# A change to a kernel

A Trainium2 kernel in Tile for eight cores. Each change is traced through the code before it is run; then its result is given, and at the end why.

## The inputs

From the reference program:

~~~python
kernel_name = 'mk_adj_resnorm_d4_adj_r2_878009'
~~~

The reference program's inputs, by name, type and shape, before any split over the cores:

~~~text
x: bfloat16 [64, 128, 256]
adj: bfloat16 [64, 128, 128]
nodemask: bfloat16 [64, 128]
L0_gnn_W1: bfloat16 [512, 256]
L0_gnn_b1: bfloat16 [512]
L0_gnn_gamma: bfloat16 [512]
L0_gnn_beta: bfloat16 [512]
L0_gnn_W2: bfloat16 [256, 512]
L0_gnn_b2: bfloat16 [256]
L1_gnn_W: bfloat16 [256, 256]
L1_gnn_a: bfloat16 [512, 1]
L2_gnn_W: bfloat16 [256, 256]
L2_gnn_b: bfloat16 [256]
L3_gnn_Wqk: bfloat16 [256, 512]
L3_gnn_Wv: bfloat16 [256, 256]
~~~

## The kernel

This version passes the check below. Parts that the changes do not touch are left out, as marked.

~~~python
import random
from contextlib import ExitStack
import concourse.bass as bass
from concourse import mybir
from concourse.libnrt import PhysicalAddress, get_dma_mask_from_physical, logical_to_physical_core_id
_R = ("core_a", "core_b", "hbm")
EPS = 1e-5
NEG = -9e15
def input_shard_spec():
    return {
        "x": (_R, None, None),
        "adj": (_R, None, None),
        "nodemask": (_R, None),
    }
def cV(n, rate=1, ps=0, ptr=0, acc=0):
    return ((62 if ps else 66) + 60 * ptr + n / rate) / 0.96 + 65 * acc
def cS(n, ps=0, ptr=0, acc=0):
    return ((61 if ps else 112) + n) / 1.2 + 93 * (ptr + acc)
def cP(n):
    return 140 + 1.9 * n
def cT(cols, k):
    return cols * 0.52 + 3 * k
class PS:
    def __init__(self, shape, dt):
        self.shape, self.dt, self.t = shape, dt, None
    def __getitem__(self, i):
        return self.t[i]
class Op:
    __slots__ = ("alts", "r", "w", "deps", "succ", "bl", "npred", "t0", "t1", "eng", "fn", "ready", "bias", "idx", "need", "cand", "cost", "grp")
class Plan:
    def __init__(self):
        self.ops, self.wr, self.rd, self.bias, self.grp = [], {}, {}, 0.0, 0
        self.users = {}
    def op(self, r, w, **alts):
        o = Op()
        o.alts = list(alts.items())
        o.r, o.w = [self._k(k) for k in r], [self._k(k) for k in w]
        o.deps, o.succ, o.bias, o.idx, o.grp = set(), [], self.bias, len(self.ops), self.grp
        for t, s in o.r:
            for q, s2 in self.wr.get(id(t), ()):
                if s is None or s2 is None or s == s2:
                    o.deps.add(q)
            self.rd.setdefault(id(t), []).append((o, s))
        for t, s in o.w:
            for q, s2 in self.wr.get(id(t), []) + self.rd.get(id(t), []):
                if q is not o and (s is None or s2 is None or s == s2):
                    o.deps.add(q)
            self.wr.setdefault(id(t), []).append((o, s))
        for t in {id(t): t for t, _ in o.r + o.w}.values():
            if isinstance(t, PS):
                self.users.setdefault(id(t), []).append(o)
        self.ops.append(o)
        return o
    @staticmethod
    def _k(k):
        return k if isinstance(k, tuple) else (k, None)
    LAT = {"T": 195, "V": 145, "S": 110, "P": 100, "D": 2000, "N": 2300}
    COLD = 4500.0
    PRICE = {"V": 0.8, "S": 0.4, "P": 0.1}
    def link(self):
        for o in self.ops:
            for d in o.deps:
                d.succ.append(o)
            o.need = [t for t in {id(t): t for t, _ in o.r + o.w}.values() if isinstance(t, PS)]
            m = min(a[1][0] for a in o.alts)
            o.cand = [(e, c, fn, 0.0 if len(o.alts) == 1 else 0.5 * (c - m) + self.PRICE[e] * c) for e, (c, fn) in o.alts]
        for o in reversed(self.ops):
            c = min(a[1][0] for a in o.alts)
            o.bl = c + max((s.bl + self.LAT.get(o.alts[0][0], 0) for s in o.succ), default=0.0)
    def run(self, prio, slot, alloc=None, nbanks=8):
        LAT = self.LAT
        free = {}
        bank_free, busy = [0.0] * nbanks, [False] * nbanks
        bank_of, left = {}, {k: len(v) for k, v in self.users.items()}
        for o in self.ops:
            o.npred, o.ready = len(o.deps), 0.0
        avail = [o for o in self.ops if not o.npred]
        end, last, none = 0.0, {}, {}
        while avail:
            best = None
            fb = sorted(bank_free[i] for i in range(nbanks) if not busy[i])
            for o in avail:
                base = o.ready
                n = sum(id(t) not in bank_of for t in o.need)
                if n:
                    if len(fb) < n:
                        continue
                    base = max(base, fb[n - 1])
                pr = prio[o.idx]
                for e, c, fn, pen in o.cand:
                    s = max(base, free.get(e, 0.0))
                    for t in o.need:
                        for e2, t2 in last.get(id(t), none).items():
                            if e2 != e and t2 > s:
                                s = t2
                    key = ((s + pen) // slot, pr, o.idx)
                    if best is None or key < best[0]:
                        best = (key, o, e, c, fn, s)
            assert best is not None, "no PSUM bank"
            _, o, e, c, fn, s = best
            for t in o.need:
                if id(t) not in bank_of:
                    i = min((i for i in range(nbanks) if not busy[i]), key=lambda i: bank_free[i])
                    busy[i] = True
                    bank_of[id(t)] = i
                    if alloc:
                        t.t = alloc(t.shape, t.dt, i)
            t1 = s + (1.6 * c if e == "T" and s < self.COLD else c)
            free[e] = t1
            o.eng, o.cost = e, c
            end = max(end, t1)
            if alloc:
                fn()
            avail.remove(o)
            lat = LAT.get(e, 0)
            for q in o.succ:
                q.npred -= 1
                q.ready = max(q.ready, t1 if e == "T" == q.cand[0][0] else t1 + lat)
                if not q.npred:
                    avail.append(q)
            for t in o.need:
                last.setdefault(id(t), {})[e] = t1 + lat
                left[id(t)] -= 1
                if not left[id(t)]:
                    i = bank_of[id(t)]
                    busy[i] = False
                    bank_free[i] = t1 + lat
        return end
    def search(self, tries):
        rnd = random.Random(1)
        best = None
        for sg in (0.0, 1500.0, 3000.0, 4500.0, 6000.0, 9000.0):
            pr = [sg * o.bias - o.bl for o in self.ops]
            for sl in (1.0, 100.0, 250.0):
                t = self.run(pr, sl)
                if best is None or t < best[0]:
                    best = (t, pr, sl)
        groups = sorted({o.grp for o in self.ops})
        first = best[0]
        for k in range(tries):
            t, pr, sl = best
            new = list(pr)
            if k % 2:
                for o in rnd.sample(self.ops, 1 + rnd.randrange(12)):
                    new[o.idx] += rnd.gauss(0.0, 3000.0)
            else:
                for g in rnd.sample(groups, 1 + rnd.randrange(2)):
                    d = rnd.gauss(0.0, 2500.0)
                    for o in self.ops:
                        if o.grp == g:
                            new[o.idx] += d
            if rnd.random() < 0.1:
                sl = rnd.choice((1.0, 50.0, 100.0, 200.0, 300.0))
            t2 = self.run(new, sl)
            if t2 <= t:
                best = (t2, new, sl)
        print("schedule", round(first), round(best[0]), best[2])
        return best
def kernel(tc, ins, outs):
    nc = tc.nc
    f32, bf = mybir.dt.float32, mybir.dt.bfloat16
    A = mybir.AluOpType
    F = mybir.ActivationFunctionType
    X = mybir.AxisListType.X
    V, S, P, T = nc.vector, nc.scalar, nc.gpsimd, nc.tensor
    out = outs[0]
    NG = 8
    SIZES = [2, 2, 2, 2]
    NB = len(SIZES)
    OFF = [sum(SIZES[:b]) for b in range(NB)]
    G0 = SIZES[0]
    pl = Plan()
    op = pl.op
    with ExitStack() as st:
        sb = st.enter_context(tc.tile_pool(name="sb", bufs=1))
        pp = st.enter_context(tc.tile_pool(name="pp", bufs=1, space=bass.MemoryType.PSUM))
        def tl(shape, dt, name):
            return sb.tile(shape, dt, name=name, tag=name)
        def ps(shape, dt=f32):
            return PS(shape, dt)
        def alloc(shape, dt, i):
            return pp.tile(shape, dt, name=f"ps{i}", tag=f"ps{i}")
        adj0 = tl([128, G0, 128], bf, "adj0")
        adjr = tl([128, NG - G0, 128], bf, "adjr")
        x0 = tl([128, G0, 256], bf, "x0")
        xr = tl([128, NG - G0, 256], bf, "xr")
        w1n = tl([128, 4, 256], bf, "w1n")
        w2n = tl([128, 2, 512], bf, "w2n")
        smA = tl([12, 128], bf, "smA")
        smB = tl([12, 128], bf, "smB")
        b2r = tl([1, 256], bf, "b2r")
        bgz = tl([max(SIZES), max(SIZES), 256], bf, "bgz")
        wg1 = tl([128, 2, 256], bf, "wg1")
        wg2 = tl([128, 2, 256], bf, "wg2")
        wqk = tl([128, 2, 512], bf, "wqk")
        wv = tl([128, 2, 256], bf, "wv")
        def load(eng, t0, dst, src, key=None):
            q = {nc.sync: "D", nc.scalar: "S", P: "P"}[eng]
            eng.dma_start(out=dst, in_=src)
            return t0
        def ready(key, t):
            o = op([], [key], D0=(t, lambda: None))
            return o
        def arrives(t, *tiles):
            for x_ in tiles:
                o = op([], [x_], **{f"L{len(pl.ops)}": (t, lambda: None)})
        idf = tl([128, 128], f32, "idf")
        idb = tl([128, 128], bf, "idb")
        id2 = tl([128, 128], bf, "id2")
        ones = tl([128, 128], bf, "ones")
# ... lines 211 to 214 left out
        warm = tl([128, 1], f32, "warm")
        wsrc = tl([128, 256], bf, "wsrc")
        rbz = [tl([128, SIZES[b], SIZES[b]], bf, f"rbz{b}") for b in range(NB)]
        vec = lambda n: ins[n].rearrange("(c p) -> c p", p=128)
        with tc.manual_schedule():
            V.memset(wsrc[:], 0.0)
            V.memset(warm[:], 0.0)
            V.memset(idf[:], 0.0)
# ... lines 223 to 243 left out
            P.dma_start(out=b2r[:], in_=ins["L0_gnn_b2"][:].unsqueeze(0))
            for g in range(max(SIZES)):
                P.dma_start(out=bgz[g:g + 1, g, :], in_=ins["L2_gnn_b"][:].unsqueeze(0))
            V.memset(ones[:], 1.0)
            V.memset(c512[:], 1.0 / 512)
            V.memset(cn[:], -1.0 / 256)
            for z in rbz:
                V.memset(z[:], 0.0)
            V.tensor_copy(out=idb[:], in_=idf[:])
        arrives(2350, adj0)
        arrives(3050, x0)
        arrives(4200, w1n)
        arrives(3300, smA)
        arrives(6500, smB)
        arrives(5300, adjr)
        arrives(6150, w2n)
        arrives(7400, xr)
        arrives(5000, b2r)
        arrives(6500, bgz)
        arrives(7800, wg1)
        arrives(8200, wg2)
        arrives(9000, wqk)
        arrives(9400, wv)
        arrives(450, wsrc)
        arrives(1700, idf, idb, ones, nhalf, cn, c512)
        op([idf], [id2], V=(cV(128, 2), lambda: V.tensor_scalar(out=id2[:], in0=idf[:], scalar1=2.0, scalar2=None, op0=A.mult)))
        def f():
            for k in range(2):
                V.tensor_scalar(out=cm[:, k, k * 128:(k + 1) * 128], in0=idf[:], scalar1=1.0 / 256, scalar2=None, op0=A.subtract)
        arrives(2300, (cm, "z"))
        op([idf, (cm, "z")], [(cm, "f")], V=(290, f))
        pwu = ps([128, 256])
        for i in range(18):
            op([wsrc], [(pwu, i)], T=(cT(256, 1), lambda: T.matmul(pwu[:], wsrc[:, 0:128], wsrc[:], start=True, stop=True)))
        smT = tl([128, 24], f32, "smT")
        for i, sm_ in enumerate((smA, smB)):
            p = ps([128, 12], bf)
            op([sm_, idb], [p], T=(60, lambda p=p, sm_=sm_: T.transpose(p[:], sm_[:], idb[:12, :12])))
            op([p], [(smT, i)], V=(cV(12, 1, 1), lambda p=p, i=i: V.tensor_copy(out=smT[:, 12 * i:12 * i + 12], in_=p[:])))
        B1, MK, GA, BE, AA = 0, 4, 12, 16, 20
        def col(i, n):
            return smT[:, i:i + n]
        def bc(ap, n):
            return ap.unsqueeze(2).to_broadcast([128, ap.shape[1], n])
        def adj_g(b, g):
            return adj0[:, g, :] if b == 0 else adjr[:, OFF[b] - G0 + g, :]
        def adj_b(b):
            return adj0[:] if b == 0 else adjr[:, OFF[b] - G0:OFF[b] - G0 + SIZES[b], :]
        def x_g(b, g):
            return x0[:, g, :] if b == 0 else xr[:, OFF[b] - G0 + g, :]
        def x_b(b):
            return x0[:] if b == 0 else xr[:, OFF[b] - G0:OFF[b] - G0 + SIZES[b], :]
        def evac(dst, dkey, src, skey, n, rate=1, r=()):
            op([skey, *r], [dkey], S=(cS(n, 1), lambda: S.copy(out=dst(), in_=src())),
               V=(cV(n, rate, 1), lambda: V.tensor_copy(out=dst(), in_=src())))
        def scaled(G, dst, src, dkey, pairs, n, r=()):
            dt_, st_, sc_ = dst, src, pairs
            def onP():
                P.tensor_tensor(out=dt_(), in0=st_(), in1=bc(sc_(), n), op=A.mult)
            def onV():
                for g in range(G):
                    V.tensor_scalar(out=dt_()[:, g, :], in0=st_()[:, g, :], scalar1=sc_()[:, g:g + 1], scalar2=None, op0=A.mult)
            op(list(r), [dkey], P=(cP(G * n), onP), V=(G * cV(n, 4, 0, 1), onV))
        AD = [dict() for _ in range(NB)]
        D = [dict() for _ in range(NB)]
        W = {}
        def adj_prep(b):
            G = SIZES[b]
            N = G * 128
            src = adj0 if b == 0 else adjr
            pT = ps([128, G, 128], bf)
            def f():
                for g in range(G):
                    T.transpose(pT[:, g, :], adj_g(b, g), idb[:])
            op([src, idb], [pT], T=(cT(N, G), f))
            adjT = tl([128, G, 128], bf, f"adjT{b}")
            HT = tl([128, G, 128], bf, f"HT{b}")
            H = tl([128, G, 128], bf, f"H{b}")
            wc = tl([128, G], bf, f"wc{b}")
            op([pT], [wc], V=(cV(G, 1, 1), lambda: V.tensor_copy(out=wc[:], in_=pT[:, :, 0])))
            op([pT], [HT], V=(cV(N, 2, 1), lambda: V.tensor_scalar(out=HT[:], in0=pT[:], scalar1=0.0, scalar2=None, op0=A.not_equal)))
            evac(lambda: adjT[:], adjT, lambda: pT[:], pT, N, 2)
            op([src], [H], V=(cV(N, 4), lambda: V.tensor_scalar(out=H[:], in0=adj_b(b), scalar1=0.0, scalar2=None, op0=A.not_equal)))
            pc = ps([128, 2, G])
            def f():
                for g in range(G):
                    T.matmul(pc[:, 0, g:g + 1], H[:, g, :], ones[:, 0:1], start=True, stop=True)
                    T.matmul(pc[:, 1, g:g + 1], HT[:, g, :], wc[:, g:g + 1], start=True, stop=True)
            op([H, HT, wc, ones], [pc], T=(46 * G, f))
            mx = tl([128, 2, G], f32, f"mx{b}")
            rc = tl([128, 2, G], f32, f"rc{b}")
            Dn = tl([128, G], f32, f"Dn{b}")
            op([pc], [mx], V=(cV(4, 1, 1), lambda: V.tensor_scalar(out=mx[:], in0=pc[:], scalar1=1.2e-38, scalar2=None, op0=A.max)))
            op([mx], [rc], V=(cV(16), lambda: V.reciprocal(out=rc[:], in_=mx[:])))
            op([pc, rc], [Dn], V=(cV(4, 1, 1), lambda: V.scalar_tensor_tensor(
                out=Dn[:], in0=pc[:, 1, :], scalar=0.0, in1=rc[:, 1, :], op0=A.is_gt, op1=A.mult)))
            HBT = tl([128, G, 128], bf, f"HBT{b}")
            HD = tl([128, G, 128], bf, f"HD{b}")
            scaled(G, lambda: HBT[:], lambda: HT[:], HBT, lambda: rc[:, 0, :], 128, [HT, rc])
            scaled(G, lambda: HD[:], lambda: H[:], HD, lambda: Dn[:], 128, [H, Dn])
            pH = ps([128, G, 128], bf)
            def f():
                for g in range(G):
                    T.transpose(pH[:, g, :], HD[:, g, :], idb[:])
            op([HD, idb], [pH], T=(cT(N, G), f))
            HDT = tl([128, G, 128], bf, f"HDT{b}")
            evac(lambda: HDT[:], HDT, lambda: pH[:], pH, N, 2)
            pP = ps([128, G, 128])
            def f():
                for g in range(G):
                    T.matmul(pP[:, g, :], HBT[:, g, :], HDT[:, g, :], start=True, stop=True)
            op([HBT, HDT], [pP], T=(cT(N, G), f))
            PT = tl([128, G, 128], bf, f"PT{b}")
            evac(lambda: PT[:], PT, lambda: pP[:], pP, N)
            AD[b].update(adjT=adjT, HT=HT, PT=PT)
        def adj_prep2(b):
            G = SIZES[b]
            N = G * 128
            d = AD[b]
            adjT, HT = d["adjT"], d["HT"]
            idg = idb[:].unsqueeze(1).to_broadcast([128, G, 128])
            nm = tl([128, G, 128], bf, f"nm{b}")
            AT = tl([128, G, 128], bf, f"AT{b}")
            op([adjT], [nm], V=(cV(N, 4), lambda: V.tensor_scalar(out=nm[:], in0=adjT[:], scalar1=0.5, scalar2=NEG, op0=A.is_le, op1=A.mult)))
            op([HT, idb], [AT], V=(cV(N, 2), lambda: V.tensor_tensor(out=AT[:], in0=HT[:], in1=idg, op=A.max)))
            pd = ps([128, G])
            def f():
                for g in range(G):
                    T.matmul(pd[:, g:g + 1], AT[:, g, :], ones[:, 0:1], start=True, stop=True)
            op([AT, ones], [pd], T=(23 * G, f))
            deg = tl([128, G], f32, f"deg{b}")
            dinv = tl([128, G], f32, f"dinv{b}")
            sqd = tl([128, G], f32, f"sqd{b}")
            evac(lambda: deg[:], deg, lambda: pd[:], pd, G)
            op([deg, nhalf], [dinv], P=(700, lambda: P.tensor_tensor(out=dinv[:], in0=deg[:], in1=nhalf[:, 0:G], op=A.pow)))
            op([deg, dinv], [sqd], V=(cV(G), lambda: V.tensor_tensor(out=sqd[:], in0=deg[:], in1=dinv[:], op=A.mult)))
            ATd = tl([128, G, 128], bf, f"ATd{b}")
            scaled(G, lambda: ATd[:], lambda: AT[:], ATd, lambda: dinv[:], 128, [AT, dinv])
            pt = ps([G, 128])
            op([sqd, idf], [pt], T=(131, lambda: T.transpose(pt[:], sqd[:], idf[:])))
            sqT = tl([G, 128], bf, f"sqT{b}")
            evac(lambda: sqT[:], sqT, lambda: pt[:], pt, 128)
            d.update(nm=nm, dinv=dinv, ATd=ATd, sqT=sqT)
        def prep_L0a():
            w1T = tl([128, 2, 512], bf, "w1T")
            for k in range(2):
                p = ps([128, 512], bf)
                def f(p=p, k=k):
                    for c in range(4):
                        T.transpose(p[:, c * 128:(c + 1) * 128], w1n[:, c, k * 128:(k + 1) * 128], idb[:])
                op([w1n, idb], [p], T=(cT(512, 4), f))
                evac(lambda k=k: w1T[:, k, :], (w1T, k), lambda p=p: p[:], p, 512, 2)
            W["w1T"] = w1T
        def prep_L0b():
            w2T = tl([128, 4, 256], bf, "w2T")
            for h in range(2):
                p = ps([128, 2, 256], bf)
                def f(p=p, h=h):
                    for i in range(2):
                        for k in range(2):
                            T.transpose(p[:, i, k * 128:(k + 1) * 128], w2n[:, k, (2 * h + i) * 128:(2 * h + i + 1) * 128], idb[:])
                op([w2n, idb], [p], T=(cT(512, 4), f))
                evac(lambda h=h: w2T[:, 2 * h:2 * h + 2, :], (w2T, h), lambda p=p: p[:], p, 512, 2)
            gb2 = tl([128, 4, 2], bf, "gb2")
# ... lines 408 to 410 left out
            def f():
                for k in range(2):
                    for c in range(4):
                        T.matmul(pcl[:, k, :], w2T[:, c, k * 128:(k + 1) * 128], gb2[:, c, :], start=(c == 0), stop=(c == 3))
# ... lines 415 to 418 left out
            def onP():
                P.tensor_tensor(out=dg[:].rearrange("p k j c -> p (k j) c"), in0=idb[:].unsqueeze(1).to_broadcast([128, 4, 128]),
                                in1=bc(wcl[:].rearrange("p k j -> p (k j)"), 128), op=A.mult)
            def onV():
                for k in range(2):
                    for j in range(2):
                        V.tensor_scalar(out=dg[:, k, j, :], in0=idb[:], scalar1=wcl[:, k, j:j + 1], scalar2=None, op0=A.mult)
            op([wcl, idb], [dg], V=(4 * cV(128, 4, 0, 1), onV), P=(cP(512), onP))
            pm = ps([128, 2, 256])
            def f():
                for j in range(2):
                    for k in range(2):
                        T.matmul(pm[:, j, k * 128:(k + 1) * 128], ones[:], dg[:, k, j, :], start=True, stop=True)
            op([dg, ones], [pm], T=(cT(512, 4), f))
            w2x = tl([128, 4, 256], bf, "w2x")
            bwB = tl([128, 256], bf, "bwB")
# ... lines 435 to 437 left out
            for c in range(4):
                op([w2T, smT, wm], [(w2x, c)], V=(cV(256, 1, 0, 1), lambda c=c: V.scalar_tensor_tensor(
                    out=w2x[:, c, :], in0=w2T[:, c, :], scalar=col(GA + c, 1), in1=wm[:], op0=A.mult, op1=A.subtract)))
            W.update(w2x=w2x, bwB=bwB)
        def prep_L1():
            p = ps([128, 2, 256], bf)
            def f(p=p):
                for o_ in range(2):
                    for k in range(2):
                        T.transpose(p[:, o_, k * 128:(k + 1) * 128], wg1[:, k, o_ * 128:(o_ + 1) * 128], idb[:])
            op([wg1, idb], [p], T=(cT(512, 4), f))
            wgT = tl([128, 2, 256], bf, "wgT")
            evac(lambda: wgT[:], wgT, lambda p=p: p[:], p, 512, 2)
# ... lines 451 to 453 left out
            def f():
                for k in range(2):
                    for j in range(2):
                        for o_ in range(2):
                            T.matmul(p2[:, k, j:j + 1], wgT[:, o_, k * 128:(k + 1) * 128], ab[:, 2 * j + o_:2 * j + o_ + 1],
                                     start=(o_ == 0), stop=(o_ == 1))
            op([wgT, ab], [p2], T=(185, f))
            wa = tl([128, 4], f32, "wa")
# ... lines 462 to 468 left out
        def prep_L3():
# ... lines 470 to 472 left out
                def f(p=p, h=h):
                    for i in range(2):
                        c = 2 * h + i
                        for k in range(2):
                            T.matmul(p[:, i, :], wqk[:, k, c * 128:(c + 1) * 128], cm[:, k, :], start=(k == 0), stop=(k == 1))
# ... lines 478 to 480 left out
            def f():
                for k in range(2):
                    for c in range(2):
                        T.matmul(pm[:, k, :], wqT[:, c, k * 128:(k + 1) * 128], wqT[:, 2 + c, :], start=(c == 0), stop=(c == 1))
            op([wqT], [pm], T=(cT(1024, 4), f))
            M = tl([128, 2, 256], bf, "M")
            op([pm], [M], S=(cS(512, 1), lambda: S.mul(out=M[:], in_=pm[:], mul=1.0 / 16)),
               V=(cV(512, 1, 1), lambda: V.tensor_scalar(out=M[:], in0=pm[:], scalar1=1.0 / 16, scalar2=None, op0=A.mult)))
            pt = ps([128, 2, 256])
            def f():
                for o_ in range(2):
                    for k in range(2):
                        T.matmul(pt[:, o_, :], wv[:, k, o_ * 128:(o_ + 1) * 128], cm[:, k, :], start=(k == 0), stop=(k == 1))
# ... lines 494 to 497 left out
            def f():
                for k in range(2):
                    for o_ in range(2):
                        T.matmul(pv[:, k, :], wvT[:, o_, k * 128:(k + 1) * 128], cm[:, o_, :], start=(o_ == 0), stop=(o_ == 1))
# ... lines 502 to 505 left out
        def ln_stats(b, tag, src, skey, psum):
            G = SIZES[b]
            N = G * 128
            stt = tl([128, G, 6], f32, f"st_{tag}{b}")
            mv = tl([128, G, 2], f32, f"mv_{tag}{b}")
            for g in range(G):
                op([skey(g)], [(stt, g)], V=(cV(256, 1, psum), lambda g=g: V.bn_stats(out=stt[:, g, :], in_=src(g))))
            for g in range(G):
                op([(stt, g)], [(mv, g)], V=(75, lambda g=g: V.bn_aggr(out=mv[:, g, :], in_=stt[:, g, :])))
            return mv
        def rstd_of(b, tag, var, key):
            G = SIZES[b]
            N = G * 128
            r = tl([128, G], f32, f"r_{tag}{b}")
            ve = tl([128, G], f32, f"ve_{tag}{b}")
            op([key], [ve], V=(cV(G), lambda: V.tensor_scalar(out=ve[:], in0=var(), scalar1=EPS, scalar2=None, op0=A.add)),
               P=(170, lambda: P.tensor_scalar(out=ve[:], in0=var(), scalar1=EPS, scalar2=None, op0=A.add)))
            op([ve, nhalf], [r], P=(670, lambda: P.tensor_tensor(out=r[:], in0=ve[:], in1=nhalf[:, 0:G], op=A.pow)))
            return r
        def transposed(b, tag, x):
            G = SIZES[b]
            N = G * 128
            p = ps([128, 2, G, 128], bf)
            for g in range(G):
                def f(g=g):
                    for k in range(2):
                        T.transpose(p[:, k, g, :], x[:, g, k * 128:(k + 1) * 128], idb[:])
                op([(x, g), idb], [(p, g)], T=(cT(256, 2), f))
            xT = tl([128, 2, N], bf, f"xT_{tag}{b}")
            evac(lambda: xT[:], xT, lambda: p[:].rearrange("p k g n -> p k (g n)"), p, 2 * N, 2)
            return xT
        def L0(b):
            G = SIZES[b]
            N = G * 128
            d, ad = D[b], AD[b]
            PT = ad["PT"]
# ... lines 542 to 544 left out
            def f():
                for k in range(2):
                    for g in range(G):
                        T.matmul(p1[:, k, g, :], x_g(b, g)[:, k * 128:(k + 1) * 128], PT[:, g, :], start=True, stop=True)
# ... lines 549 to 552 left out
            for h in range(2):
# ... lines 554 to 556 left out
                    def f(p=p, c=c, i=i):
                        for k in range(2):
                            T.matmul(p[:, i, :], w1T[:, k, c * 128:(c + 1) * 128], t1[:, k, :], start=(k == 0), stop=(k == 1))
                    op([w1T, t1], [(p, i)], T=(cT(2 * N, 2), f))
                for i in range(2):
                    c = 2 * h + i
                    op([(p, i), (smT, 0)], [(rT, c)],
                       S=(cS(N, 1, 1), lambda p=p, c=c, i=i: S.activation(out=rT[:, c, :], in_=p[:, i, :], func=F.Relu, bias=col(B1 + c, 1))),
                       V=(cV(N, 1, 1, 1), lambda p=p, c=c, i=i: V.tensor_scalar(
                           out=rT[:, c, :], in0=p[:, i, :], scalar1=col(B1 + c, 1), scalar2=0.0, op0=A.add, op1=A.max)))
            rq = tl([128, 4, N], bf, f"rq{b}")
            for h in range(2):
                hs = slice(2 * h, 2 * h + 2)
                op([(rT, 2 * h), (rT, 2 * h + 1)], [(rq, h)],
                   P=(cP(2 * N), lambda hs=hs: P.tensor_tensor(out=rq[:, hs, :], in0=rT[:, hs, :], in1=rT[:, hs, :], op=A.mult)),
                   V=(cV(2 * N, 2), lambda hs=hs: V.tensor_tensor(out=rq[:, hs, :], in0=rT[:, hs, :], in1=rT[:, hs, :], op=A.mult)),
                   S=(cS(2 * N), lambda hs=hs: S.activation(out=rq[:, hs, :], in_=rT[:, hs, :], func=F.Square)))
            pe = ps([128, 2, G])
            def f():
                for g in range(G):
                    for i, q in ((0, rT), (1, rq)):
                        for c in range(4):
                            T.matmul(pe[:, i, g:g + 1], q[:, c, g * 128:(g + 1) * 128], c512[:, 0:1], start=(c == 0), stop=(c == 3))
# ... lines 580 to 584 left out
            op([hm], [m2], P=(150, lambda: P.tensor_tensor(out=m2[:], in0=hm[:, 0, :], in1=hm[:, 0, :], op=A.mult)),
               V=(cV(G), lambda: V.tensor_tensor(out=m2[:], in0=hm[:, 0, :], in1=hm[:, 0, :], op=A.mult)))
            op([hm, m2], [hv], P=(150, lambda: P.tensor_tensor(out=hv[:], in0=hm[:, 1, :], in1=m2[:], op=A.subtract)),
               V=(cV(G), lambda: V.tensor_tensor(out=hv[:], in0=hm[:, 1, :], in1=m2[:], op=A.subtract)))
# ... lines 589 to 591 left out
                    def f(g=g, h=h):
                        for c in (2 * h, 2 * h + 1):
                            T.matmul(qs[:, g, :], rT[:, c, g * 128:(g + 1) * 128], w2x[:, c, :], start=(c == 0), stop=(c == 3))
# ... lines 595 to 597 left out
            for g in range(G):
                op([(qs, g), rh], [(v, g)],
                   S=(cS(256, 1, 1), lambda g=g: S.activation(out=v[:, g, :], in_=qs[:, g, :], func=F.Copy, scale=rh[:, g:g + 1])),
                   V=(cV(256, 1, 1, 1), lambda g=g: V.tensor_scalar(
                       out=v[:, g, :], in0=qs[:, g, :], scalar1=rh[:, g:g + 1], scalar2=None, op0=A.mult)))
            y = ps([128, G, 256])
            for g in range(G):
                def f(g=g):
                    T.matmul(y[:, g, :], PT[:, g, :], bwB[:], start=True, stop=False)
                    T.matmul(y[:, g, :], id2[:], x_g(b, g), start=False, stop=False)
                    T.matmul(y[:, g, :], ones[0:1, :], b2r[:], start=False, stop=False)
                    T.matmul(y[:, g, :], PT[:, g, :], v[:, g, :], start=False, stop=True)
                op([PT, bwB, xk, b2r, ones, id2, (v, g)], [(y, g)], T=(cT(1024, 4), f))
            mv = ln_stats(b, "l0", lambda g: y[:, g, :], lambda g: (y, g), 1)
            r = rstd_of(b, "l0", lambda: mv[:, :, 1], mv)
            nmr = tl([128, G], f32, f"nmr{b}")
            op([mv, r], [nmr], V=(cV(G), lambda: V.scalar_tensor_tensor(out=nmr[:], in0=mv[:, :, 0], scalar=-1.0, in1=r[:], op0=A.mult, op1=A.mult)))
            x1 = tl([128, G, 256], bf, f"x1{b}")
            for g in range(G):
                op([(y, g), mv, r, nmr], [(x1, g)],
                   S=(cS(256, 1, 2), lambda g=g: S.activation(
                       out=x1[:, g, :], in_=y[:, g, :], func=F.Identity, scale=r[:, g:g + 1], bias=nmr[:, g:g + 1])),
                   V=(cV(256, 1, 1, 2), lambda g=g: V.tensor_scalar(
                       out=x1[:, g, :], in0=y[:, g, :], scalar1=mv[:, g, 0:1], scalar2=r[:, g:g + 1], op0=A.subtract, op1=A.mult)))
            d["x1"] = x1
        def L1(b):
            G = SIZES[b]
            N = G * 128
            d, ad = D[b], AD[b]
            x1, war, nm = d["x1"], W["war"], ad["nm"]
            xT = transposed(b, "1", x1)
            p = ps([128, G, 128])
            def f():
                pf = p[:].rearrange("p a b -> p (a b)")
                for k in range(2):
                    T.matmul(pf, war[:, k, 0, :], xT[:, k, :], start=(k == 0), stop=False)
                T.matmul(pf, idb[:], nm[:].rearrange("p a b -> p (a b)"), start=False, stop=False)
                for g in range(G):
                    for k in range(2):
                        T.matmul(p[:, g, :], xT[:, k, g * 128:(g + 1) * 128], war[:, k, 1, :], start=False,
                                 stop=(g == G - 1 and k == 1))
            op([war, xT, nm, idb], [p], T=(cT(3 * N + 4 * 128, 7), f))
            sc = tl([128, G, 128], f32, f"sc{b}")
            e = tl([128, G, 128], f32, f"e{b}")
            op([p], [sc], S=(cS(N, 1), lambda: S.mul(out=sc[:], in_=p[:], mul=0.2)))
            op([p, sc], [e], V=(cV(N, 1, 1), lambda: V.tensor_tensor(out=e[:], in0=p[:], in1=sc[:], op=A.max)))
            mxn = tl([128, G], f32, f"mxn{b}")
            op([p], [mxn], V=(cV(N, 1, 1), lambda: V.tensor_reduce(out=mxn[:], in_=p[:], axis=X, op=A.max, negate=True)))
            nmx = tl([128, G], f32, f"nmx{b}")
            op([mxn], [nmx], V=(cV(G), lambda: V.scalar_tensor_tensor(
# ... lines 648 to 657 left out
            for g in range(G):
                def f(g=g):
                    for k in range(2):
                        T.matmul(pw[:, g, :], xT[:, k, g * 128:(g + 1) * 128], wg1[:, k, :], start=(k == 0), stop=(k == 1))
                op([xT, wg1], [(pw, g)], T=(cT(2 * 256, 2), f))
            for g in range(G):
                op([(pw, g), rs], [(wh, g)],
                   S=(cS(256, 1, 1), lambda g=g: S.activation(out=wh[:, g, :], in_=pw[:, g, :], func=F.Copy, scale=rs[:, g:g + 1])),
                   V=(cV(256, 1, 1, 1), lambda g=g: V.tensor_scalar(
                       out=wh[:, g, :], in0=pw[:, g, :], scalar1=rs[:, g:g + 1], scalar2=None, op0=A.mult)))
            ph = ps([128, G, 256])
            for g in range(G):
                op([(at, g), (wh, g)], [(ph, g)], T=(cT(256, 1), lambda g=g: T.matmul(ph[:, g, :], at[:, g, :], wh[:, g, :], start=True, stop=True)))
            ex = tl([128, G, 256], bf, f"ex{b}")
            mn = tl([128, G, 256], bf, f"mn{b}")
            em = tl([128, G, 256], bf, f"em{b}")
            t = tl([128, G, 256], bf, f"t1r{b}")
            op([ph], [ex], S=(cS(512, 1), lambda: S.activation(out=ex[:], in_=ph[:], func=F.Exp)))
            op([ex], [mn], V=(cV(512, 4), lambda: V.tensor_scalar(out=mn[:], in0=ex[:], scalar1=1.0, scalar2=-1.0, op0=A.min, op1=A.add)))
            op([mn, x1], [em], V=(cV(512, 2), lambda: V.tensor_tensor(out=em[:], in0=mn[:], in1=x1[:], op=A.add)),
               P=(cP(512), lambda: P.tensor_tensor(out=em[:], in0=mn[:], in1=x1[:], op=A.add)))
            op([ph, em], [t], V=(cV(512, 1, 1), lambda: V.scalar_tensor_tensor(
                out=t[:], in0=ph[:], scalar=0.0, in1=em[:], op0=A.max, op1=A.add)))
            mv = ln_stats(b, "l1", lambda g: t[:, g, :], lambda g: t, 0)
            r = rstd_of(b, "l1", lambda: mv[:, :, 1], mv)
            x2 = tl([128, G, 256], bf, f"x2{b}")
            for g in range(G):
                op([t, mv, r], [(x2, g)], V=(cV(256, 4, 0, 2), lambda g=g: V.tensor_scalar(
                    out=x2[:, g, :], in0=t[:, g, :], scalar1=mv[:, g, 0:1], scalar2=r[:, g:g + 1], op0=A.subtract, op1=A.mult)))
            d["x2"] = x2
        def L2(b):
            G = SIZES[b]
            N = G * 128
            d, ad = D[b], AD[b]
            x2, ATd, sqT, dinv = d["x2"], ad["ATd"], ad["sqT"], ad["dinv"]
            p2 = ps([128, 2, G, 128])
            for g in range(G):
                def f(g=g):
                    for k in range(2):
                        T.matmul(p2[:, k, g, :], x2[:, g, k * 128:(k + 1) * 128], ATd[:, g, :], start=True, stop=True)
                op([(x2, g), ATd], [(p2, g)], T=(cT(256, 2), f))
            t2 = tl([128, 2, N], bf, f"t2{b}")
            evac(lambda: t2[:], t2, lambda: p2[:].rearrange("p k g n -> p k (g n)"), p2, 512)
            pa = ps([128, G, 256])
            th = tl([128, G, 256], bf, f"th{b}")
            t3 = tl([128, G, 256], bf, f"t3{b}")
            for g in range(G):
                def f(g=g):
                    T.matmul(pa[:, g, :], sqT[:], bgz[0:G, g, :], start=True, stop=False)
                    for k in range(2):
                        T.matmul(pa[:, g, :], t2[:, k, g * 128:(g + 1) * 128], wg2[:, k, :], start=False, stop=(k == 1))
                op([sqT, bgz, t2, wg2], [(pa, g)], T=(cT(768, 3), f))
            for g in range(G):
                op([(pa, g), dinv], [(th, g)], S=(cS(256, 1, 1), lambda g=g: S.activation(
                    out=th[:, g, :], in_=pa[:, g, :], func=F.Tanh, scale=dinv[:, g:g + 1])))
            op([th, x2], [t3], V=(cV(512, 2), lambda: V.tensor_tensor(out=t3[:], in0=th[:], in1=x2[:], op=A.add)),
               P=(cP(512), lambda: P.tensor_tensor(out=t3[:], in0=th[:], in1=x2[:], op=A.add)))
            d.update(t3=t3)
        oT = [tl([128, SIZES[b], 256], bf, f"o{b}") for b in range(NB)]
        OUT = object()
# ... lines 718 to 720 left out
        def L3(b):
            G = SIZES[b]
            N = G * 128
            d, ad = D[b], AD[b]
            t3, adjT = d["t3"], ad["adjT"]
            M, wvc = W["M"], W["wvc"]
            rm = tl([128, G], f32, f"rm{b}")
            ve = tl([128, G], f32, f"ve{b}")
            xT = transposed(b, "3", t3)
            nm3 = tl([128, G], f32, f"nm3{b}")
            sq = tl([128, G, 256], bf, f"sq{b}")
            r3 = tl([128, G], f32, f"r3{b}")
            v3 = tl([128, G], f32, f"v3{b}")
            if b == NB - 1:
                mv3 = ln_stats(b, "l2", lambda g: t3[:, g, :], lambda g: t3, 0)
                op([mv3], [nm3], V=(cV(G), lambda: V.tensor_scalar(out=nm3[:], in0=mv3[:, :, 0], scalar1=-1.0, scalar2=None, op0=A.mult)))
                def f():
                    P.tensor_scalar(out=v3[:], in0=mv3[:, :, 1], scalar1=EPS, scalar2=None, op0=A.add)
                    P.tensor_tensor(out=r3[:], in0=v3[:], in1=nhalf[:, 0:G], op=A.pow)
                op([mv3, nhalf], [r3, v3], P=(900, f))
            else:
                pm = ps([128, G])
                def f():
                    for g in range(G):
                        for k in range(2):
                            T.matmul(pm[:, g:g + 1], xT[:, k, g * 128:(g + 1) * 128], cn[:, 0:1], start=(k == 0), stop=(k == 1))
                op([xT, cn], [pm], T=(46 * G, f))
                evac(lambda: nm3[:], nm3, lambda: pm[:], pm, G)
                vs3 = tl([128, G], f32, f"vs3{b}")
                for g in range(G):
                    op([t3, nm3], [(sq, g), (vs3, g)], S=(cS(256, 0, 1, 1), lambda g=g: S.activation(
                        out=sq[:, g, :], in_=t3[:, g, :], func=F.Square, bias=nm3[:, g:g + 1], accum_out=vs3[:, g:g + 1])),
                       V=(cV(256, 1, 0, 1, 1), lambda g=g: V.scalar_tensor_tensor(
                           out=sq[:, g, :], in0=t3[:, g, :], scalar=nm3[:, g:g + 1], in1=t3[:, g, :], op0=A.add, op1=A.mult,
                           accum_out=vs3[:, g:g + 1])))
                def f():
                    P.tensor_scalar(out=v3[:], in0=vs3[:], scalar1=1.0 / 256, scalar2=EPS, op0=A.mult, op1=A.add)
                    P.tensor_tensor(out=r3[:], in0=v3[:], in1=nhalf[:, 0:G], op=A.pow)
                op([vs3, nhalf], [r3, v3], P=(900, f))
# ... lines 760 to 768 left out
            else:
                op([v3, mv3], [ve], V=(cV(G), lambda: V.scalar_tensor_tensor(
                    out=ve[:], in0=v3[:], scalar=EPS, in1=mv3[:, :, 1], op0=A.mult, op1=A.add)))
            pq = ps([128, 2, N])
            for k in range(2):
                def f(k=k):
                    for j in range(2):
                        T.matmul(pq[:, k, :], M[:, j, k * 128:(k + 1) * 128], xT[:, j, :], start=(j == 0), stop=(j == 1))
                op([M, xT], [(pq, k)], T=(cT(2 * N, 2), f))
            qT = tl([128, 2, N], bf, f"qT{b}")
            evac(lambda: qT[:], qT, lambda: pq[:], pq, 512)
            pg = ps([128, G, 128])
            def f():
                for g in range(G):
                    for k in range(2):
                        T.matmul(pg[:, g, :], xT[:, k, g * 128:(g + 1) * 128], qT[:, k, g * 128:(g + 1) * 128],
                                 start=(k == 0), stop=(k == 1))
            op([xT, qT], [pg], T=(cT(512, 4), f))
            pr = tl([128, G, 128], bf, f"pr{b}")
            op([pg, adjT], [pr], V=(cV(N, 1, 1), lambda: V.tensor_tensor(out=pr[:], in0=pg[:], in1=adjT[:], op=A.mult)))
            pw = ps([G, 128])
            def f():
                for g in range(G):
                    T.matmul(pw[:], rbz[b][:, g, :], pr[:, g, :], start=(g == 0), stop=(g == G - 1))
            op([pr, rbz[b]], [pw], T=(cT(N, G), f))
            w = tl([G, 128], f32, f"w{b}")
            op([pw, rmT], [w], V=(cV(128, 1, 1), lambda: V.tensor_tensor(out=w[:], in0=pw[:], in1=rmT[:], op=A.mult)))
            mxn = tl([G, 1], f32, f"wmx{b}")
            op([w], [mxn], V=(cV(128), lambda: V.tensor_reduce(out=mxn[:], in_=w[:], axis=X, op=A.max, negate=True)))
            we = tl([G, 128], f32, f"we{b}")
            ws = tl([G, 1], f32, f"ws{b}")
# ... lines 800 to 804 left out
            pa = ps([128, G])
            op([we, wn], [pa], T=(110, lambda: T.matmul(pa[:], we[:], wn[:], start=True, stop=True)))
            u = tl([128, G, 256], bf, f"u{b}")
            pv = ps([128, G, 256])
            for g in range(G):
                def f(g=g):
                    for k in range(2):
                        T.matmul(pv[:, g, :], xT[:, k, g * 128:(g + 1) * 128], wvc[:, k, :], start=(k == 0), stop=(k == 1))
                op([xT, wvc] if b == NB - 1 else [xT, wvc, mxn], [(pv, g)], T=(cT(512, 2), f))
            for g in range(G):
                op([(pv, g), pa, t3], [(u, g)], V=(cV(256, 1, 1, 1), lambda g=g: V.scalar_tensor_tensor(
                    out=u[:, g, :], in0=pv[:, g, :], scalar=pa[:, g:g + 1], in1=t3[:, g, :], op0=A.mult, op1=A.add)))
            vsu = tl([128, G], f32, f"vsu{b}")
            if b < NB - 1:
                for g in range(G):
                    op([(u, g), nm3], [(sq, g), (vsu, g)], S=(cS(256, 0, 1, 1), lambda g=g: S.activation(
                        out=sq[:, g, :], in_=u[:, g, :], func=F.Square, bias=nm3[:, g:g + 1], accum_out=vsu[:, g:g + 1])),
                       V=(cV(256, 1, 0, 1, 1), lambda g=g: V.scalar_tensor_tensor(
                           out=sq[:, g, :], in0=u[:, g, :], scalar=nm3[:, g:g + 1], in1=u[:, g, :], op0=A.add, op1=A.mult,
                           accum_out=vsu[:, g:g + 1])))
            else:
# ... lines 826 to 831 left out
                        out=jk[:, g, :], in0=pv[:, g, :], scalar=2.0 / 256, in1=t3[:, g, :], op0=A.mult, op1=A.mult,
                        accum_out=svt[:, g:g + 1])))
            vf = tl([128, G], f32, f"vf{b}")
            r = tl([128, G], f32, f"rf{b}")
            o = oT[b]
            parts = [slice(g, g + 1) for g in range(G)] if b == NB - 1 else [slice(0, G)]
            for i, q in enumerate(parts):
                gs = range(G)[q]
                if b == NB - 1:
                    for g in gs:
                        op([pa, (svv, g), (svt, g)], [(vsu, g)], V=(cV(1, 1, 1, 1), lambda g=g: V.scalar_tensor_tensor(
                            out=vsu[:, g:g + 1], in0=pa[:, g:g + 1], scalar=svv[:, g:g + 1], in1=svt[:, g:g + 1], op0=A.mult, op1=A.add)))
                        op([pa, (vsu, g), ve], [(vf, i)], V=(cV(1, 1, 1, 1), lambda g=g: V.scalar_tensor_tensor(
                            out=vf[:, g:g + 1], in0=vsu[:, g:g + 1], scalar=pa[:, g:g + 1], in1=ve[:, g:g + 1], op0=A.mult, op1=A.add)))
                else:
                    op([ve, *((vsu, g) for g in gs)], [(vf, i)], V=(cV(G), lambda q=q: V.scalar_tensor_tensor(
                    out=vf[:, q], in0=vsu[:, q], scalar=1.0 / 256, in1=ve[:, q], op0=A.mult, op1=A.add)))
                op([(vf, i), nhalf], [(r, i)], P=(350 + 160 * len(gs), lambda q=q: P.tensor_tensor(
                    out=r[:, q], in0=vf[:, q], in1=nhalf[:, q], op=A.pow)))
                for g in gs:
                    op([(u, g), nm3, (r, i)], [(o, g)], V=(cV(256, 4, 0, 2), lambda g=g: V.tensor_scalar(
                        out=o[:, g, :], in0=u[:, g, :], scalar1=nm3[:, g:g + 1], scalar2=r[:, g:g + 1], op0=A.add, op1=A.mult)))
                arr, sem = object(), len(sends)
                sends.append(arr)
                def send(q=q, gs=gs, sem=sem):
                    for arm in tc.SwitchCoreId([mybir.EngineType.Pool, mybir.EngineType.SP]):
                        rank = arm.logical % 8
                        if rank:
                            dst, mask = route(arm, rank)
                            cc.remote_dma(every[b][:, rank - 1, q], o[:, q], remote_sem=cc.sems[sem], pid=dst.pnc,
                                          routing_id=dst.rid, dma_engine_mask=mask)
                        else:
                            cc.wait_entry_barrier(synchronizes=[every[b][:, :, q]])
                            total = sum(bin(route(arm, k)[1]).count("1") for k in range(1, 8))
                            cc.wait_inc(cc.sems[sem], total, acquire=[every[b][:, :, q]])
                            nc.sync.dma_start(out=ov[:, 0, OFF[b] + q.start:OFF[b] + q.stop, :], in_=o[:, q, :])
                            for g in gs:
                                nc.sync.dma_start(out=ov[:, 1:8, OFF[b] + g, :], in_=every[b][:, :, g, :])
                op([(o, g) for g in gs], [arr], P=(100, send))
                op([arr], [(every[b], i)], N=(1200 * len(gs), lambda: None))
                op([(every[b], i)], [(OUT, (b, i))], D=(1460 * len(gs), lambda: None))
        def route(arm, r):
            root = arm.logical - arm.logical % 8
            node = arm.node_id_4
            src = logical_to_physical_core_id(root + r, node)
            dst = logical_to_physical_core_id(root, node)
            return PhysicalAddress.from_phys(dst), get_dma_mask_from_physical(src, dst)
        with tc.collective(replica_groups=[list(range(8))], shared_outs=[e[:] for e in every], sems=NB + SIZES[-1] - 1) as cc:
# ... lines 880 to 882 left out
            for i, (f, *b) in enumerate(steps):
                pl.grp = i + 1
                pl.bias = OFF[b[0]] / 2 if b else 0.0
                f(*b)
            pl.link()
            best = pl.search(600)
            with tc.manual_schedule():
                pl.run(best[1], best[2], alloc)
            print({e: round(sum(o.cost for o in pl.ops if o.eng == e)) for e in "TVSPD"})
~~~

## The check

Each version is built for the chip and then run in the instruction-level simulator with its race detector on. The run must end, and the outputs must be finite and agree with the reference within bounds. A version can fail by a data race, a semaphore race, a deadlock, NaN or inf, wrong values, a read of memory that it has not written, or a refusal by the build. The simulator fills memory that was never written with NaN and refuses most reads of bytes that still belong to an earlier tile. Tile gives a tile its slot at its first write; tiles of one tag take their slots in the order in which the code first writes them, while other ready work may be reordered; a deadlock over slots is found when the kernel is built.

## Change 1, to the kernel above

~~~diff
--- before.py
+++ after.py
@@ -364,8 +364,10 @@
             idg = idb[:].unsqueeze(1).to_broadcast([128, G, 128])
             nm = tl([128, G, 128], bf, f"nm{b}")
             AT = tl([128, G, 128], bf, f"AT{b}")
-            op([adjT], [nm], V=(cV(N, 4), lambda: V.tensor_scalar(out=nm[:], in0=adjT[:], scalar1=0.5, scalar2=NEG, op0=A.is_le, op1=A.mult)))
-            op([HT, idb], [AT], V=(cV(N, 2), lambda: V.tensor_tensor(out=AT[:], in0=HT[:], in1=idg, op=A.max)))
+            op([adjT], [nm], V=(cV(N, 4), lambda: V.tensor_scalar(out=nm[:], in0=adjT[:], scalar1=0.5, scalar2=NEG, op0=A.is_le, op1=A.mult)),
+               P=(370, lambda: P.tensor_scalar(out=nm[:], in0=adjT[:], scalar1=0.5, scalar2=NEG, op0=A.is_le, op1=A.mult)))
+            op([HT, idb], [AT], V=(cV(N, 2), lambda: V.tensor_tensor(out=AT[:], in0=HT[:], in1=idg, op=A.max)),
+               P=(cP(N), lambda: P.tensor_tensor(out=AT[:], in0=HT[:], in1=idg, op=A.max)))
             pd = ps([128, G])
             def f():
                 for g in range(G):
@@ -683,6 +685,8 @@
             x2 = tl([128, G, 256], bf, f"x2{b}")
             for g in range(G):
                 op([t, mv, r], [(x2, g)], V=(cV(256, 4, 0, 2), lambda g=g: V.tensor_scalar(
+                    out=x2[:, g, :], in0=t[:, g, :], scalar1=mv[:, g, 0:1], scalar2=r[:, g:g + 1], op0=A.subtract, op1=A.mult)),
+                   P=(535, lambda g=g: P.tensor_scalar(
                     out=x2[:, g, :], in0=t[:, g, :], scalar1=mv[:, g, 0:1], scalar2=r[:, g:g + 1], op0=A.subtract, op1=A.mult)))
             d["x2"] = x2
         def L2(b):
@@ -850,6 +854,8 @@
                     out=r[:, q], in0=vf[:, q], in1=nhalf[:, q], op=A.pow)))
                 for g in gs:
                     op([(u, g), nm3, (r, i)], [(o, g)], V=(cV(256, 4, 0, 2), lambda g=g: V.tensor_scalar(
+                        out=o[:, g, :], in0=u[:, g, :], scalar1=nm3[:, g:g + 1], scalar2=r[:, g:g + 1], op0=A.add, op1=A.mult)),
+                       P=(535, lambda g=g: P.tensor_scalar(
                         out=o[:, g, :], in0=u[:, g, :], scalar1=nm3[:, g:g + 1], scalar2=r[:, g:g + 1], op0=A.add, op1=A.mult)))
                 arr, sem = object(), len(sends)
                 sends.append(arr)
~~~

### Trace

1. The hunks in order.
   - adj_prep2, `nm`: a `P=(370, ...)` alternative that reads `adjT` and writes `nm`, both bf16 [128, 2, 128] in SBUF.
   - adj_prep2, `AT`: a `P=(cP(N), ...)` alternative with inputs `HT` and `idg` (stride-0 view of `idb`).
   - L1, `x2[:, g, :]`: a P alternative that reads `t`, `mv[:, g, 0:1]`, `r[:, g:g + 1]`.
   - L3, `o[:, g, :]`: a P alternative that reads `u`, `nm3`, `r`; `o` then feeds `send`.
   
   No bank, tag, semaphore or shape is altered.

2. How is an alternative used? `o.cand` holds one entry per engine with a penalty `0.5 * (c - m) + self.PRICE[e] * c`, and `PRICE` has "V", "S" and "P". For `nm`, N = 256: V costs (66+64)/0.96 = 135 and P 370, so P carries 117.5 + 37 = 154.5 against 108 for V. Only one `fn` runs per operation, in `run` with `alloc`. No double write arises.

3. Operand legality: does any new Pool operand lie in PSUM? The Trainium skill's PSUM page bars GpSimd from PSUM altogether.
   - `adjT`, `HT`, `nm`, `AT` come from `tl`, hence pool `sb`.
   - `t = tl([128, G, 256], bf, ...)`; `ph` in PSUM is consumed earlier, on S and V.
   - `mv` comes from `ln_stats` (`tl`), `r` from `rstd_of` (`tl`).
   - `u = tl(...)`; the PSUM tiles `pv` and `pa` are read by V when `u` is made. `nm3` and L3's `r` are `tl`.
   
   All are SBUF.

4. Opcodes and scalars. `P.tensor_scalar` already runs with two operations (`op0=A.mult, op1=A.add`). The new calls add is_le/mult, and subtract/mult or add/mult with two [128, 1] scalars. Both scalars are fp32: `mv`, `r`, `nm3` are all declared f32, so a shared dtype holds. `idb[:].unsqueeze(1).to_broadcast(...)` is an input of the printed `onP` of `dg`, so the view form is already in use there. A specific Pool rule on `is_le` or `max` is not stated by the Trainium skill; nothing printed forbids either.

5. Values. `nm` is 1.0·NEG or 0·NEG, the same expressions as on V. `AT` is a maximum of 0/1 values, exact. `x2` is (t − mean)·r, and `o` is (u + nm3)·r; nm3 is the negated mean in both branches. Scalars and operator order match the V forms exactly.

6. Can two engines collide in a tile? For G = 2, `(x2, 0)` may go to V and `(x2, 1)` to Pool; columns 0..255 and 256..511 are disjoint. L2's reader uses `[(x2, g), ATd]`, and t3 reads whole `x2`, which depends on both writers through the `s is None` match. The lambdas bind `g=g`; `t`, `mv`, `r`, `x2` are not rebound afterwards in L1, and `o`, `u`, `r` stay fixed inside one L3 call.

7. Pool after Pool: `r` is written by Pool `pow` and now possibly read by Pool at once. The GPSIMD page warns about partitions written by a different core. Here every operand starts at partition 0 over 128 partitions, so core k reads partitions 16k..16k+15, the ones it wrote, and that case does not arise; the order itself comes from Tile, which tracks `r` and makes the wait for this pair. Where V wrote `mv` or `u`, the access is a traced cross-engine dependency for which Tile makes the wait.

8. `send`: could the remote DMA read `o` before the Pool write lands? Plan order holds by `op([(o, g) for g in gs], [arr], ...)`. Order on the Pool queue alone would not suffice, but Tile tracks the write to `o[:, g, :]` against both `cc.remote_dma(..., o[:, q], ...)` and SP's `nc.sync.dma_start(... in_=o[:, q, :])`, and supplies semaphores. For b = 0, q covers both slices; for b = 3, i = 0 and 1 each cover one, with its own `cc.sems[sem]`. Seven senders still sum to `total`.

9. Could Pool work queued behind a rank-0 wait close a cycle? Ranks 1–7 wait for no data from rank 0's later work; they only send. Existing Pool `pow` operations of later batches already stand behind earlier sends. `run` emits in dependency order, since an operation enters `avail` only at `npred` zero, so each queue follows one topological order.

10. Banks: new timings may alter the search, and "no PSUM bank" is an assertion. The changed operations are SBUF only and hold no bank. Holders that need another new bank are few: for instance `qs` waiting on `pe`, or `pv` on `pa`, about one per batch with four batches. Exhausting eight looks remote. Part of the code in `prep_L1`, `prep_L3` and the stage list is left out, so this is not proved for every trial.

11. Weighing: no fault is found. The riskiest new access is Pool's write of `o` ahead of the remote DMA, closed by `op([(o, g) for g in gs], [arr], ...)` together with Tile's tracked dependency. The small remainder is builder acceptance of the new Pool opcodes and the shifted schedule. The forecast is a pass.

Verdict before the run: it passes the check (chance of passing: 86 in 100).

### Result

The version was refused by the build.

~~~text
AssertionError: tensor_tensor on nc.gpsimd: max with in0 dt.bfloat16, in1 dt.bfloat16 and out dt.bfloat16 has no Pool-engine datapath: with a floating-point out the Pool engine runs only pow, or add, subtract and mult on floating-point inputs (neuron-cc: NCC_IBIR766 "the Pool engine only supports pow/add/subtract/mult for float TensorTensor", or NCC_IXCG966 / NCC_IXCG083 when in0 is a 32- or 64-bit integer); use nc.vector.tensor_tensor
~~~

## Trying a fix

The message names a `tensor_tensor` on `nc.gpsimd` with `max` and bfloat16 for in0, in1 and out. With a floating-point output, Pool runs only pow, add, subtract and mult there. In `adj_prep2`, `HT` (in0), the view `idg` of `idb` (in1) and `AT` (out) are all `bf`, and the change added a `P=(cP(N), ...)` alternative with `op=A.max`. `run` calls the chosen `fn` when it has `alloc`; the final schedule placed an `AT` on Pool, and the build refused that call. Step 4 of the trace let `max` through. A repair must keep `max` off Pool. A plain add would not serve: it gives 2 where `HT` holds a one on the diagonal. Dropping this one alternative keeps the other three. No other printed Pool `tensor_tensor` uses an operation outside the list.

~~~diff
--- before.py
+++ after.py
@@ -367,6 +367,5 @@
             op([adjT], [nm], V=(cV(N, 4), lambda: V.tensor_scalar(out=nm[:], in0=adjT[:], scalar1=0.5, scalar2=NEG, op0=A.is_le, op1=A.mult)),
                P=(370, lambda: P.tensor_scalar(out=nm[:], in0=adjT[:], scalar1=0.5, scalar2=NEG, op0=A.is_le, op1=A.mult)))
-            op([HT, idb], [AT], V=(cV(N, 2), lambda: V.tensor_tensor(out=AT[:], in0=HT[:], in1=idg, op=A.max)),
-               P=(cP(N), lambda: P.tensor_tensor(out=AT[:], in0=HT[:], in1=idg, op=A.max)))
+            op([HT, idb], [AT], V=(cV(N, 2), lambda: V.tensor_tensor(out=AT[:], in0=HT[:], in1=idg, op=A.max)))
             pd = ps([128, G])
             def f():
~~~

`AT` has only its V form again, so the refused call can no longer be emitted. The `nm`, `x2` and `o` alternatives stay; they are `tensor_scalar` calls on SBUF operands, outside the rule that the message quotes. The remaining risk is a second refusal that the first hid, above all `is_le` on Pool or the two pointer scalars, and a new schedule from the search. Dependencies and values are unchanged, so a pass is more likely than not. Chance of passing: 82 in 100.

The patched version passed the check.

The run confirms that returning `AT` to V cures the refusal and that the remaining version passes the check; it was not run on a chip. The patch adds no order. It gives up one of the change's four Pool alternatives, and with it the choice of Pool for `AT`. The pass does not show that the Pool forms of `nm`, `x2` or `o` were ever chosen, so their legality on Pool is not proven by it.

## Why change 1 failed

The deciding rule comes from the build's message: it limits which operators a floating-point `tensor_tensor` may use on Pool. Before the change `AT` had only its V form, so the scheduler had no Pool choice to make.

The new form could win. With N = 256, V costs (66 + 128)/0.96 = 202 with penalty 162. Pool costs 140 + 486.4 = 626 with penalty 212 + 63 = 275. Apart from slot rounding, Pool is preferred once V would start more than roughly 113 ns later than Pool. Which batch's `AT` met the refusal is not shown.

On a chip. The build refuses this version, so no program exists and nothing reaches a chip.

The trace in hindsight. Step 4 failed. It closed the question of `max` with "nothing printed forbids either", so legality was assumed from an absence.

The printed code gave a warning sign, not a proof: every earlier printed Pool `tensor_tensor` uses mult, add, subtract or pow, while each printed `tensor_tensor` with `op=A.max` stood on V. The new `max` was the only operator of a new Pool `tensor_tensor` outside that set and deserved to stay open as the chief risk. Step 11 instead named the write of `o` as riskiest and left builder acceptance of the new opcodes to a small remainder.

Step 4 also called the broadcast view "already in use" on Pool. The printed `onP` of `dg` is only an alternative, so its execution is not shown.

Step 9 spoke of work behind "a rank-0 wait". By default `cc.wait_inc` executes nothing and holds no engine; later accesses to the acquired buffers wait.

Step 2's costs recount correctly to rounding. The patched version keeps Pool `nm` with `is_le` as an alternative and passes, but whether the schedule chose it is not shown, so that form stays unsettled.

To carry over. When a change adds a Pool alternative for an elementwise `tensor_tensor`, check the ALU operator against the output and input dtypes: by this message, a floating-point out allows only pow, or add, subtract and mult on floating-point inputs. An alternative that the scheduler may choose must be legal even if it is rarely chosen.
